# A change to a kernel

A Trainium2 kernel in Tile for eight cores. Each change is traced through the code before it is run; then its result is given, and at the end why.

## The inputs

From the reference program:

~~~python
kernel_name = 'mk_prb_d1_jaxref_r8_8176f8'
~~~

The reference program's inputs, by name, type and shape, before any split over the cores:

~~~text
L0_attn_h: bfloat16 [4, 512, 128]
L0_attn_Wq: bfloat16 [128, 1024]
L0_attn_Wk: bfloat16 [128, 1024]
L0_attn_Wv: bfloat16 [128, 1024]
L0_attn_Wo: bfloat16 [1024, 128]
L0_attn_gamma: bfloat16 [128]
L0_attn_beta: bfloat16 [128]
L0_ffn_router_w: bfloat16 [8, 128]
L0_ffn_gate_w: bfloat16 [8, 128, 256]
L0_ffn_gate_b: bfloat16 [8, 256]
L0_ffn_up_w: bfloat16 [8, 128, 256]
L0_ffn_up_b: bfloat16 [8, 256]
L0_ffn_down_w: bfloat16 [8, 256, 128]
L0_ffn_down_b: bfloat16 [8, 128]
~~~

## The kernel

This version passes the check below.

~~~python
import math
from concourse import bass, mybir
from concourse.libnrt import (
    PhysicalAddress,
    get_dma_mask_from_physical,
    logical_to_physical_core_id,
)
FP32 = mybir.dt.float32
BF16 = mybir.dt.bfloat16
U32 = mybir.dt.uint32
ACT = mybir.ActivationFunctionType
OP = mybir.AluOpType
AX = mybir.AxisListType
CORES = 8
P = 128
D = 128
NH = 8
DH = 64
TOK = 512
NE = 8
LN_EPS = 1e-5
SCALE = 1.0 / math.sqrt(DH)
def input_shard_spec():
    return {
        "L0_attn_h": (("core_a", "core_b"), None, None),
        "L0_attn_Wq": (None, "hbm"),
        "L0_attn_Wk": (None, "hbm"),
        "L0_attn_Wv": (None, "hbm"),
        "L0_attn_Wo": ("hbm", None),
    }
def _peer(arm, rank):
    logical = arm.logical - arm.logical % CORES + rank
    phys = logical_to_physical_core_id(logical, arm.node_id_4, trn_type="TRN2")
    return PhysicalAddress.from_phys(phys), get_dma_mask_from_physical(arm.pa.phys, phys)
def kernel(tc, ins, outs):
    from contextlib import ExitStack
    nc = tc.nc
    h = ins["L0_attn_h"]
    out = outs[0]
    groups = [list(range(CORES))]
    pid = nc.sync.partition_id()
    with ExitStack() as ctx:
        cp = ctx.enter_context(tc.sbuf_pool(name="const", bufs=1))
        wp = ctx.enter_context(tc.sbuf_pool(name="work", bufs=3))
        big = ctx.enter_context(tc.psum_pool(name="big", bufs=3))
        sm = ctx.enter_context(tc.psum_pool(name="sm", bufs=2))
        x = cp.tile([P, 4, D], BF16, name="x")
        half = pid % 2
        nc.sync.dma_start(
            out=x[:, 0:2, :], in_=h[0, bass.ds(half * 256, 256), :].rearrange("(p n) d -> p n d", n=2)
        )
        nc.sync.dma_start(
            out=x[:, 2:4, :],
            in_=h[0, bass.ds(256 - half * 256, 256), :].rearrange("(p n) d -> p n d", n=2),
        )
        wk = cp.tile([P, 512], BF16, name="wk")
        wq = cp.tile([P, 512], BF16, name="wq")
        wv = cp.tile([P, 512], BF16, name="wv")
        wo = cp.tile([P, 4, D], BF16, name="wo")
        nc.scalar.dma_start(out=wk[:], in_=ins["L0_attn_Wk"][:, :])
        nc.scalar.dma_start(out=wq[:], in_=ins["L0_attn_Wq"][:, :])
        nc.sync.dma_start(out=wv[:], in_=ins["L0_attn_Wv"][:, :])
        rw = cp.tile([NE, D], BF16, name="rw")
        nc.sync.dma_start(out=rw[:], in_=ins["L0_ffn_router_w"][:, :])
        gw = cp.tile([P, NE, 256], BF16, name="gw")
        uw = cp.tile([P, NE, 256], BF16, name="uw")
        dw = cp.tile([P, NE, 2, D], BF16, name="dw")
        gb = cp.tile([P, NE, 2], BF16, name="gb")
        ub = cp.tile([P, NE, 2], BF16, name="ub")
        db = cp.tile([NE, D], BF16, name="db")
        gam = cp.tile([P, D], BF16, name="gam")
        bet = cp.tile([P, D], BF16, name="bet")
        nc.sync.dma_start(out=gw[:], in_=ins["L0_ffn_gate_w"].rearrange("e d f -> d e f"))
        nc.sync.dma_start(out=uw[:], in_=ins["L0_ffn_up_w"].rearrange("e d f -> d e f"))
        nc.sync.dma_start(out=dw[:], in_=ins["L0_ffn_down_w"].rearrange("e (p c) d -> p e c d", c=2))
        nc.sync.dma_start(out=wo[:], in_=ins["L0_attn_Wo"].rearrange("(c p) d -> p c d", p=P))
        with nc.allow_non_contiguous_dma(reason="bias columns"):
            nc.sync.dma_start(out=gb[:], in_=ins["L0_ffn_gate_b"].rearrange("e (p c) -> p e c", c=2))
            nc.sync.dma_start(out=ub[:], in_=ins["L0_ffn_up_b"].rearrange("e (p c) -> p e c", c=2))
        nc.sync.dma_start(out=db[:], in_=ins["L0_ffn_down_b"][:, :])
        nc.sync.dma_start(out=gam[:], in_=ins["L0_attn_gamma"][:].partition_broadcast(P))
        nc.sync.dma_start(out=bet[:], in_=ins["L0_attn_beta"][:].partition_broadcast(P))
        nc.scalar.preload_act_table_set("natural_log_exp_and_others")
        eps = cp.tile([P, 1], FP32, name="eps")
        nc.vector.memset(eps[:], LN_EPS)
        mhalf = cp.tile([P, 2], FP32, name="mhalf")
        nc.vector.memset(mhalf[:], -0.5)
        ident = cp.tile([P, P], BF16, name="ident")
        identf = cp.tile([P, P], FP32, name="identf")
        ones = cp.tile([P, P], BF16, name="ones")
        nc.gpsimd.memset(ones[:], 1.0)
        nc.gpsimd.memset(ident[:], 0.0)
        nc.gpsimd.affine_select(
            out=ident[:], in_=ident[:], compare_op=OP.not_equal, fill=1.0, base=0,
            pattern=[[-1, P]], channel_multiplier=1,
        )
        nc.gpsimd.tensor_copy(identf[:], ident[:])
        iota = cp.tile([P, 2, NE], FP32, name="iota")
        for e in range(NE):
            nc.gpsimd.memset(iota[:, :, e], float(e))
        vaug = cp.tile([P, 4, NH, DH + 1], BF16, name="vaug")
        nc.gpsimd.memset(vaug[:, :, :, DH : DH + 1], 1.0)
        recv = cp.tile([P, CORES, 2 * D], BF16, name="recv")
        nc.gpsimd.memset(recv[:], 0.0)
        prcv = cp.tile([P, 2, D], BF16, name="prcv")
        st = cp.tile([P, 4, 6], FP32, name="st")
        mv = cp.tile([P, 4, 2], FP32, name="mv")
        rstd = cp.tile([P, 4], FP32, name="rstd")
        negm = cp.tile([P, 4], FP32, name="negm")
        xn = cp.tile([P, 4, D], BF16, name="xn")
        xnT = cp.tile([P, TOK], BF16, name="xnT")
        for hf in range(2):
            for t in (2 * hf, 2 * hf + 1):
                nc.vector.bn_stats(st[:, t, :], x[:, t, :])
                nc.vector.bn_aggr(mv[:, t, :], st[:, t, :])
            ts = slice(2 * hf, 2 * hf + 2)
            nc.scalar.activation(rstd[:, ts], mv[:, ts, 1], ACT.Ln, bias=eps[:, 0:1])
            nc.scalar.activation(rstd[:, ts], rstd[:, ts], ACT.Exp, scale=-0.5)
            for t in (2 * hf, 2 * hf + 1):
                nc.vector.tensor_scalar(
                    xn[:, t, :], x[:, t, :], mv[:, t, 0:1], rstd[:, t : t + 1], OP.subtract, OP.mult
                )
            pt = sm.tile([P, 256], BF16, name="sm")
            for k, t in enumerate((2 * hf, 2 * hf + 1)):
                nc.tensor.transpose(pt[:, k * P : (k + 1) * P], xn[:, t, :], ident[:])
            nc.vector.tensor_copy(xnT[:, hf * 256 : (hf + 1) * 256], pt[:])
        qT = cp.tile([P, 4, TOK], BF16, name="qT")
        kT = cp.tile([P, 4, TOK], BF16, name="kT")
        for c in range(4):
            pq = big.tile([P, 2, TOK], FP32, name="big")
            nc.tensor.matmul(pq[:, 0, :], lhsT=wk[:, c * P : (c + 1) * P], rhs=xnT[:], start=True, stop=True)
            nc.tensor.matmul(pq[:, 1, :], lhsT=wq[:, c * P : (c + 1) * P], rhs=xnT[:], start=True, stop=True)
            nc.vector.tensor_copy(kT[:, c, :], pq[:, 0, :])
            nc.vector.tensor_copy(qT[:, c, :], pq[:, 1, :])
        for t2 in range(2):
            pv = big.tile([P, 2, TOK], FP32, name="big")
            for k in range(2):
                t = 2 * t2 + k
                nc.tensor.matmul(pv[:, k, :], lhsT=xnT[:, t * P : (t + 1) * P], rhs=wv[:], start=True, stop=True)
                nc.vector.tensor_copy(
                    vaug[:, t, :, 0:DH], pv[:, k, :].rearrange("p (n d) -> p n d", n=NH)
                )
        rwT = cp.tile([P, NE], BF16, name="rwT")
        pr = sm.tile([P, NE], BF16, name="sm")
        nc.tensor.transpose(pr[:], rw[:], ident[0:NE, 0:NE])
        nc.vector.tensor_copy(rwT[:], pr[:])
        xT = cp.tile([P, 256], BF16, name="xT")
        pxt = sm.tile([P, 256], BF16, name="sm")
        for t in range(2):
            nc.tensor.transpose(pxt[:, t * P : (t + 1) * P], x[:, t, :], ident[:])
        nc.vector.tensor_copy(xT[:], pxt[:])
        pl = sm.tile([P, 3, NE], FP32, name="sm")
        nc.tensor.matmul(pl[:, 2, :], lhsT=ones[:], rhs=rwT[:], start=True, stop=True)
        for t in range(2):
            nc.tensor.matmul(pl[:, t, :], lhsT=xT[:, t * P : (t + 1) * P], rhs=rwT[:], start=True, stop=True)
        raw = cp.tile([P, 3, NE], FP32, name="raw")
        nc.vector.tensor_copy(raw[:], pl[:])
        nc.vector.tensor_scalar_mul(negm[:], mv[:, :, 0], -1.0)
        lg = cp.tile([P, 2, NE], FP32, name="lg")
        top = cp.tile([P, 2, 8], FP32, name="top")
        idx = cp.tile([P, 2, 8], U32, name="idx")
        idxf = cp.tile([P, 2, 2], FP32, name="idxf")
        nb = cp.tile([P, 2], FP32, name="nb")
        ex = cp.tile([P, 2, NE], FP32, name="ex")
        zs = cp.tile([P, 2], FP32, name="zs")
        m0 = cp.tile([P, 2, NE], FP32, name="m0")
        m1 = cp.tile([P, 2, NE], FP32, name="m1")
        pe = cp.tile([P, 2, NE], FP32, name="pe")
        ss = cp.tile([P, 2], FP32, name="ss")
        for t in range(2):
            nc.vector.scalar_tensor_tensor(
                lg[:, t, :], raw[:, 2, :], negm[:, t : t + 1], raw[:, t, :], OP.mult, OP.add
            )
            nc.vector.max(top[:, t, :], lg[:, t, :])
            nc.vector.max_index(idx[:, t, :], top[:, t, :], lg[:, t, :])
        nc.vector.scalar_tensor_tensor(nb[:], top[:, :, 0], -1.0, rstd[:, 0:2], OP.mult, OP.mult)
        for t in range(2):
            nc.scalar.activation(
                ex[:, t, :], lg[:, t, :], ACT.Exp, bias=nb[:, t : t + 1], scale=rstd[:, t : t + 1],
                accum_out=zs[:, t : t + 1],
            )
        nc.vector.tensor_copy(idxf[:], idx[:, :, 0:2])
        nc.vector.tensor_tensor(m0[:], iota[:], idxf[:, :, 0:1].to_broadcast([P, 2, NE]), OP.is_equal)
        nc.vector.tensor_tensor(m1[:], iota[:], idxf[:, :, 1:2].to_broadcast([P, 2, NE]), OP.is_equal)
        nc.vector.tensor_add(m0[:], m0[:], m1[:])
        nc.vector.tensor_mul(pe[:], ex[:], m0[:])
        nc.vector.reduce_sum(ss[:], pe[:], axis=AX.X)
        nc.vector.scalar_tensor_tensor(ss[:], zs[:], 1e-9, ss[:], OP.mult, OP.add)
        nc.vector.reciprocal(ss[:], ss[:])
        nc.vector.tensor_mul(pe[:], pe[:], ss[:].unsqueeze(2).to_broadcast([P, 2, NE]))
        peT = cp.tile([NE, 256], BF16, name="peT")
        ppt = sm.tile([NE, 256], FP32, name="sm")
        for t in range(2):
            nc.tensor.transpose(ppt[:, t * P : (t + 1) * P], pe[:, t, :], identf[:])
        nc.vector.tensor_copy(peT[:], ppt[:])
        at = cp.tile([P, 4, NH * DH], BF16, name="at")
        atT = cp.tile([P, 4, TOK], BF16, name="atT")
        rinv = cp.tile([P, NH, 4], FP32, name="rinv")
        for c in range(4):
            pt_c = cp.tile([P, 4, 2, TOK], BF16, name=f"pt{c}")
            for jc in range(4):
                ps = big.tile([P, 2, TOK], FP32, name="big")
                for k in range(2):
                    r = slice(k * DH, (k + 1) * DH)
                    nc.tensor.matmul(
                        ps[:, k, :], lhsT=kT[r, c, jc * P : (jc + 1) * P], rhs=qT[r, c, :],
                        start=True, stop=True,
                    )
                nc.scalar.activation(pt_c[:, jc, :, :], ps[:], ACT.Exp, scale=SCALE)
            for k in range(2):
                n = 2 * c + k
                po = sm.tile([P, 4, DH + 1], FP32, name="sm")
                for it in range(4):
                    for jc in range(4):
                        nc.tensor.matmul(
                            po[:, it, :], lhsT=pt_c[:, jc, k, it * P : (it + 1) * P], rhs=vaug[:, jc, n, :],
                            start=jc == 0, stop=jc == 3,
                        )
                nc.vector.reciprocal(rinv[:, n, :], po[:, :, DH])
                nc.vector.tensor_mul(
                    at[:, :, n * DH : (n + 1) * DH], po[:, :, 0:DH],
                    rinv[:, n, :].unsqueeze(2).to_broadcast([P, 4, DH]),
                )
            pa = sm.tile([P, TOK], BF16, name="sm")
            for it in range(4):
                nc.tensor.transpose(pa[:, it * P : (it + 1) * P], at[:, it, c * P : (c + 1) * P], ident[:])
            nc.vector.tensor_copy(atT[:, c, :], pa[:])
        pw = sm.tile([P, 4, D], FP32, name="sm")
        for it in (2, 3, 0, 1):
            for c in range(4):
                nc.tensor.matmul(
                    pw[:, it, :], lhsT=atT[:, c, it * P : (it + 1) * P], rhs=wo[:, c, :],
                    start=c == 0, stop=c == 3,
                )
        psend = cp.tile([P, 2, D], BF16, name="psend")
        y = cp.tile([P, 2, D], FP32, name="y")
        nc.vector.tensor_copy(psend[:], pw[:, 2:4, :])
        nc.vector.tensor_add(y[:], pw[:, 0:2, :], xn[:, 0:2, :])
        with tc.collective(replica_groups=groups, shared_outs=[prcv[:], recv[:]], sems=2) as cc:
            s_pair, s_all = cc.sems
            for arm in tc.SwitchCoreId([mybir.EngineType.Pool], n=512):
                rank = arm.logical % CORES
                pa_, mask = _peer(arm, rank ^ 1)
                cc.remote_dma(
                    prcv[:], psend[:], remote_sem=s_pair, pid=pa_.pnc, routing_id=pa_.rid, dma_engine_mask=mask
                )
            cc.wait_inc(s_pair, 16, acquire=[prcv[:]])
            gbf = cp.tile([P, NE, 2], FP32, name="gbf")
            ubf = cp.tile([P, NE, 2], FP32, name="ubf")
            nc.gpsimd.tensor_copy(gbf[:], gb[:])
            nc.gpsimd.tensor_copy(ubf[:], ub[:])
            hT = cp.tile([P, NE, 2, 256], BF16, name="hT")
            for e in range(NE):
                pg = big.tile([P, 2, 2, 256], FP32, name="big")
                for c in range(2):
                    nc.tensor.matmul(
                        pg[:, 0, c, :], lhsT=gw[:, e, c::2], rhs=xnT[:, 0:256], start=True, stop=True
                    )
                for c in range(2):
                    nc.tensor.matmul(
                        pg[:, 1, c, :], lhsT=uw[:, e, c::2], rhs=xnT[:, 0:256], start=True, stop=True
                    )
                sg = wp.tile([P, 2, 256], BF16, name="sg")
                for c in range(2):
                    nc.scalar.activation(sg[:, c, :], pg[:, 0, c, :], ACT.Silu, bias=gbf[:, e, c : c + 1])
                    nc.vector.scalar_tensor_tensor(
                        hT[:, e, c, :], pg[:, 1, c, :], ubf[:, e, c : c + 1], sg[:, c, :], OP.add, OP.mult
                    )
            ffn = cp.tile([P, 2, D], FP32, name="ffn")
            for t in range(2):
                pb = sm.tile([P, D], FP32, name="sm")
                nc.tensor.matmul(pb[:], lhsT=peT[:, t * P : (t + 1) * P], rhs=db[:], start=True, stop=True)
                nc.vector.tensor_add(ffn[:, t, :], pb[:], x[:, t, :])
                pd = big.tile([P, NE, D], FP32, name="big")
                for e in range(NE):
                    for c in range(2):
                        nc.tensor.matmul(
                            pd[:, e, :], lhsT=hT[:, e, c, t * P : (t + 1) * P], rhs=dw[:, e, c, :],
                            start=c == 0, stop=c == 1,
                        )
                for e in range(NE):
                    nc.vector.scalar_tensor_tensor(
                        ffn[:, t, :], pd[:, e, :], pe[:, t, e : e + 1], ffn[:, t, :], OP.mult, OP.add
                    )
            res = cp.tile([P, 2, D], BF16, name="res")
            nc.vector.tensor_add(y[:], y[:], prcv[:])
            st2 = cp.tile([P, 2, 6], FP32, name="st2")
            mv2 = cp.tile([P, 2, 2], FP32, name="mv2")
            rs2 = cp.tile([P, 2], FP32, name="rs2")
            for t in range(2):
                nc.vector.bn_stats(st2[:, t, :], y[:, t, :])
                nc.vector.bn_aggr(mv2[:, t, :], st2[:, t, :])
            nc.vector.tensor_scalar_add(rs2[:], mv2[:, :, 1], LN_EPS)
            nc.gpsimd.tensor_tensor(rs2[:], rs2[:], mhalf[:], OP.pow)
            for t in range(2):
                nc.gpsimd.tensor_add(ffn[:, t, :], ffn[:, t, :], bet[:])
                nc.vector.scalar_tensor_tensor(
                    y[:, t, :], y[:, t, :], mv2[:, t, 0:1], gam[:], OP.subtract, OP.mult
                )
                nc.vector.scalar_tensor_tensor(
                    res[:, t, :], y[:, t, :], rs2[:, t : t + 1], ffn[:, t, :], OP.mult, OP.add
                )
            for arm in tc.SwitchCoreId([mybir.EngineType.Pool], n=512):
                rank = arm.logical % CORES
                if rank == 0:
                    cc.wait_inc(s_all, 16 * 3 + 8 * 4, acquire=[recv[:]])
                else:
                    pa_, mask = _peer(arm, 0)
                    cc.remote_dma(
                        recv[:, rank, :], res[:].rearrange("p n d -> p (n d)"), remote_sem=s_all,
                        pid=pa_.pnc, routing_id=pa_.rid, dma_engine_mask=mask,
                    )
        rows = out[:, :, :].flatten_outer_dims().rearrange("(r p n) d -> p r (n d)", p=P, n=2)
        nc.scalar.dma_start(out=rows[:, 0, :], in_=res[:].rearrange("p n d -> p (n d)"))
        nc.sync.dma_start(out=rows[:, 1:CORES, :], in_=recv[:, 1:CORES, :])
~~~

## The check

Each version is built for the chip and then run in the instruction-level simulator with its race detector on. The run must end, and the outputs must be finite and agree with the reference within bounds. A version can fail by a data race, a semaphore race, a deadlock, NaN or inf, wrong values, a read of memory that it has not written, or a refusal by the build. The simulator fills memory that was never written with NaN and refuses most reads of bytes that still belong to an earlier tile. Tile gives a tile its slot at its first write; tiles of one tag take their slots in the order in which the code first writes them, while other ready work may be reordered; a deadlock over slots is found when the kernel is built. The race detector takes semaphore waits and drains, with what follows from them, as order. Queue order serves between TensorE's matmuls and transposes, except in the row-tile case below; on another engine it does not order a compute instruction's write after an earlier compute instruction's read, whatever the distance. It also counts as data races, when nothing orders them, two engines on one PSUM bank and 32-partition quadrant, reads included; two matmuls from different row tiles of one tiling mode into one bank and quadrant; and two Pool instructions in which different Q7 cores both read or both write the same 16 partitions, the cores being counted from each operand's start partition. A wait on an engine's compute instruction covers its earlier compute instructions. Most reads of SBUF or PSUM bytes last written under another tensor's name are refused, padding included.

## Change 1, to the kernel above

~~~diff
--- before.py
+++ after.py
@@ -19,6 +19,7 @@
 TOK = 512
 NE = 8
 LN_EPS = 1e-5
+WARM = 9
 SCALE = 1.0 / math.sqrt(DH)
 def input_shard_spec():
     return {
@@ -38,27 +39,23 @@
     h = ins["L0_attn_h"]
     out = outs[0]
     groups = [list(range(CORES))]
-    pid = nc.sync.partition_id()
     with ExitStack() as ctx:
         cp = ctx.enter_context(tc.sbuf_pool(name="const", bufs=1))
         wp = ctx.enter_context(tc.sbuf_pool(name="work", bufs=3))
+        dp = ctx.enter_context(tc.tile_pool(name="dram", bufs=1, space=bass.MemoryType.DRAM))
         big = ctx.enter_context(tc.psum_pool(name="big", bufs=3))
         sm = ctx.enter_context(tc.psum_pool(name="sm", bufs=2))
         x = cp.tile([P, 4, D], BF16, name="x")
-        half = pid % 2
         nc.sync.dma_start(
-            out=x[:, 0:2, :], in_=h[0, bass.ds(half * 256, 256), :].rearrange("(p n) d -> p n d", n=2)
-        )
-        nc.sync.dma_start(
-            out=x[:, 2:4, :],
-            in_=h[0, bass.ds(256 - half * 256, 256), :].rearrange("(p n) d -> p n d", n=2),
+            out=x[:].rearrange("p (f n) d -> p f (n d)", n=2),
+            in_=h[0, :, :].rearrange("(f p n) d -> p f (n d)", f=2, n=2),
         )
         wk = cp.tile([P, 512], BF16, name="wk")
         wq = cp.tile([P, 512], BF16, name="wq")
         wv = cp.tile([P, 512], BF16, name="wv")
         wo = cp.tile([P, 4, D], BF16, name="wo")
-        nc.scalar.dma_start(out=wk[:], in_=ins["L0_attn_Wk"][:, :])
-        nc.scalar.dma_start(out=wq[:], in_=ins["L0_attn_Wq"][:, :])
+        nc.sync.dma_start(out=wk[:], in_=ins["L0_attn_Wk"][:, :])
+        nc.sync.dma_start(out=wq[:], in_=ins["L0_attn_Wq"][:, :])
         nc.sync.dma_start(out=wv[:], in_=ins["L0_attn_Wv"][:, :])
         rw = cp.tile([NE, D], BF16, name="rw")
         nc.sync.dma_start(out=rw[:], in_=ins["L0_ffn_router_w"][:, :])
@@ -66,73 +63,157 @@
         uw = cp.tile([P, NE, 256], BF16, name="uw")
         dw = cp.tile([P, NE, 2, D], BF16, name="dw")
         gb = cp.tile([P, NE, 2], BF16, name="gb")
-        ub = cp.tile([P, NE, 2], BF16, name="ub")
+        ub = cp.tile([NE, 256], BF16, name="ub")
         db = cp.tile([NE, D], BF16, name="db")
         gam = cp.tile([P, D], BF16, name="gam")
         bet = cp.tile([P, D], BF16, name="bet")
+        nc.sync.dma_start(out=wo[:], in_=ins["L0_attn_Wo"].rearrange("(c p) d -> p c d", p=P))
         nc.sync.dma_start(out=gw[:], in_=ins["L0_ffn_gate_w"].rearrange("e d f -> d e f"))
         nc.sync.dma_start(out=uw[:], in_=ins["L0_ffn_up_w"].rearrange("e d f -> d e f"))
-        nc.sync.dma_start(out=dw[:], in_=ins["L0_ffn_down_w"].rearrange("e (p c) d -> p e c d", c=2))
-        nc.sync.dma_start(out=wo[:], in_=ins["L0_attn_Wo"].rearrange("(c p) d -> p c d", p=P))
+        nc.sync.dma_start(out=ub[:], in_=ins["L0_ffn_up_b"][:, :])
+        nc.sync.dma_start(out=db[:], in_=ins["L0_ffn_down_b"][:, :])
         with nc.allow_non_contiguous_dma(reason="bias columns"):
             nc.sync.dma_start(out=gb[:], in_=ins["L0_ffn_gate_b"].rearrange("e (p c) -> p e c", c=2))
-            nc.sync.dma_start(out=ub[:], in_=ins["L0_ffn_up_b"].rearrange("e (p c) -> p e c", c=2))
-        nc.sync.dma_start(out=db[:], in_=ins["L0_ffn_down_b"][:, :])
+        nc.sync.dma_start(out=dw[:], in_=ins["L0_ffn_down_w"].rearrange("e (p c) d -> p e c d", c=2))
         nc.sync.dma_start(out=gam[:], in_=ins["L0_attn_gamma"][:].partition_broadcast(P))
         nc.sync.dma_start(out=bet[:], in_=ins["L0_attn_beta"][:].partition_broadcast(P))
         nc.scalar.preload_act_table_set("natural_log_exp_and_others")
+        ones = cp.tile([P, TOK], BF16, name="ones")
+        nc.vector.memset(ones[:], 1.0)
         eps = cp.tile([P, 1], FP32, name="eps")
         nc.vector.memset(eps[:], LN_EPS)
+        ident = cp.tile([P, P], BF16, name="ident")
+        identf = cp.tile([P, P], FP32, name="identf")
+        nc.gpsimd.affine_select(
+            out=ident[:], in_=ones[:, 0:P], compare_op=OP.is_equal, fill=0.0, base=0,
+            pattern=[[-1, P]], channel_multiplier=1,
+        )
+        hp = nc.gpsimd.partition_id() % 2
+        hv = nc.vector.partition_id() % 2
         mhalf = cp.tile([P, 2], FP32, name="mhalf")
         nc.vector.memset(mhalf[:], -0.5)
-        ident = cp.tile([P, P], BF16, name="ident")
-        identf = cp.tile([P, P], FP32, name="identf")
-        ones = cp.tile([P, P], BF16, name="ones")
-        nc.gpsimd.memset(ones[:], 1.0)
-        nc.gpsimd.memset(ident[:], 0.0)
-        nc.gpsimd.affine_select(
-            out=ident[:], in_=ident[:], compare_op=OP.not_equal, fill=1.0, base=0,
-            pattern=[[-1, P]], channel_multiplier=1,
-        )
         nc.gpsimd.tensor_copy(identf[:], ident[:])
+        vaug = cp.tile([P, 4, NH, DH + 1], BF16, name="vaug")
+        nc.gpsimd.memset(vaug[:, :, :, DH : DH + 1], 1.0)
         iota = cp.tile([P, 2, NE], FP32, name="iota")
         for e in range(NE):
             nc.gpsimd.memset(iota[:, :, e], float(e))
-        vaug = cp.tile([P, 4, NH, DH + 1], BF16, name="vaug")
-        nc.gpsimd.memset(vaug[:, :, :, DH : DH + 1], 1.0)
         recv = cp.tile([P, CORES, 2 * D], BF16, name="recv")
-        nc.gpsimd.memset(recv[:], 0.0)
         prcv = cp.tile([P, 2, D], BF16, name="prcv")
+        warm = big.tile([P, 2, TOK], FP32, name="big")
+        for _ in range(WARM):
+            nc.tensor.matmul(warm[:, 0, :], lhsT=ones[:, 0:P], rhs=ones[:], start=True, stop=True)
         st = cp.tile([P, 4, 6], FP32, name="st")
-        mv = cp.tile([P, 4, 2], FP32, name="mv")
-        rstd = cp.tile([P, 4], FP32, name="rstd")
-        negm = cp.tile([P, 4], FP32, name="negm")
+        mv = cp.tile([P, 4, 3], FP32, name="mv")
         xn = cp.tile([P, 4, D], BF16, name="xn")
         xnT = cp.tile([P, TOK], BF16, name="xnT")
         for hf in range(2):
             for t in (2 * hf, 2 * hf + 1):
                 nc.vector.bn_stats(st[:, t, :], x[:, t, :])
-                nc.vector.bn_aggr(mv[:, t, :], st[:, t, :])
+                nc.vector.bn_aggr(mv[:, t, 0:2], st[:, t, :])
             ts = slice(2 * hf, 2 * hf + 2)
-            nc.scalar.activation(rstd[:, ts], mv[:, ts, 1], ACT.Ln, bias=eps[:, 0:1])
-            nc.scalar.activation(rstd[:, ts], rstd[:, ts], ACT.Exp, scale=-0.5)
+            nc.scalar.activation(mv[:, ts, 2], mv[:, ts, 1], ACT.Ln, bias=eps[:, 0:1])
+            nc.scalar.activation(mv[:, ts, 2], mv[:, ts, 2], ACT.Exp, scale=-0.5)
+        for hf in range(2):
             for t in (2 * hf, 2 * hf + 1):
                 nc.vector.tensor_scalar(
-                    xn[:, t, :], x[:, t, :], mv[:, t, 0:1], rstd[:, t : t + 1], OP.subtract, OP.mult
+                    xn[:, t, :], x[:, t, :], mv[:, t, 0:1], mv[:, t, 2:3], OP.subtract, OP.mult
                 )
             pt = sm.tile([P, 256], BF16, name="sm")
             for k, t in enumerate((2 * hf, 2 * hf + 1)):
                 nc.tensor.transpose(pt[:, k * P : (k + 1) * P], xn[:, t, :], ident[:])
-            nc.vector.tensor_copy(xnT[:, hf * 256 : (hf + 1) * 256], pt[:])
+            if hf == 0:
+                nc.scalar.copy(xnT[:, hf * 256 : (hf + 1) * 256], pt[:])
+            else:
+                nc.vector.tensor_copy(xnT[:, hf * 256 : (hf + 1) * 256], pt[:])
+        xo = cp.tile([P, 2, D], BF16, name="xo")
+        mvo = cp.tile([P, 2, 3], FP32, name="mvo")
+        xno = cp.tile([P, 2, D], BF16, name="xno")
+        xnTo = cp.tile([P, 256], BF16, name="xnTo")
+        nc.gpsimd.tensor_copy(xo[:], x[:, bass.ds(hp * 2, 2), :])
+        nc.gpsimd.tensor_copy(mvo[:], mv[:, bass.ds(hp * 2, 2), :])
+        nc.gpsimd.tensor_copy(xnTo[:], xnT[:, bass.ds(hp * 256, 256)])
+        nc.gpsimd.tensor_copy(xno[:], xn[:, bass.ds(hp * 2, 2), :])
+        rwT = cp.tile([P, NE], BF16, name="rwT")
+        xT = cp.tile([P, 256], BF16, name="xT")
+        raw = cp.tile([P, 3, NE], FP32, name="raw")
+        lg = cp.tile([P, 2, NE], FP32, name="lg")
+        top = cp.tile([P, 2, 8], FP32, name="top")
+        idx = cp.tile([P, 2, 8], U32, name="idx")
+        idxf = cp.tile([P, 2, 2], FP32, name="idxf")
+        ex = cp.tile([P, 2, NE], FP32, name="ex")
+        zs = cp.tile([P, 2], FP32, name="zs")
+        m0 = cp.tile([P, 2, NE], FP32, name="m0")
+        m1 = cp.tile([P, 2, NE], FP32, name="m1")
+        pe = cp.tile([P, 2, NE], FP32, name="pe")
+        ss = cp.tile([P, 2], FP32, name="ss")
+        peT = cp.tile([NE, 256], BF16, name="peT")
+        pdr = dp.tile([NE, 256], BF16, name="pdr")
+        pbc = cp.tile([P, NE, 256], BF16, name="pbc")
+        psel = cp.tile([NE, NE, 256], BF16, name="psel")
+        xnp = cp.tile([P, NE, 256], BF16, name="xnp")
+        def bc(ap):
+            return ap.unsqueeze(2).to_broadcast([P, 2, NE])
+        def router_logits():
+            pr = sm.tile([P, NE], BF16, name="sm")
+            nc.tensor.transpose(pr[:], rw[:], ident[0:NE, 0:NE])
+            nc.vector.tensor_copy(rwT[:], pr[:])
+            pxt = sm.tile([P, 256], BF16, name="sm")
+            for t in range(2):
+                nc.tensor.transpose(pxt[:, t * P : (t + 1) * P], xo[:, t, :], ident[:])
+            nc.vector.tensor_copy(xT[:], pxt[:])
+            pl = sm.tile([P, 3, NE], FP32, name="sm")
+            nc.tensor.matmul(pl[:, 2, :], lhsT=ones[:, 0:P], rhs=rwT[:], start=True, stop=True)
+            for t in range(2):
+                nc.tensor.matmul(pl[:, t, :], lhsT=xT[:, t * P : (t + 1) * P], rhs=rwT[:], start=True, stop=True)
+            nc.vector.tensor_copy(raw[:], pl[:])
+        def router_probs():
+            nc.gpsimd.tensor_tensor(m0[:], raw[:, 2:3, :].to_broadcast([P, 2, NE]), bc(mvo[:, :, 0]), OP.mult)
+            nc.gpsimd.tensor_tensor(lg[:], raw[:, 0:2, :], m0[:], OP.subtract)
+            for t in range(2):
+                nc.vector.max(top[:, t, :], lg[:, t, :])
+                nc.vector.max_index(idx[:, t, :], top[:, t, :], lg[:, t, :])
+            nc.vector.tensor_copy(idxf[:], idx[:, :, 0:2])
+            nc.gpsimd.tensor_tensor(lg[:], lg[:], bc(top[:, :, 0]), OP.subtract)
+            nc.gpsimd.tensor_tensor(lg[:], lg[:], bc(mvo[:, :, 2]), OP.mult)
+            nc.scalar.activation(ex[:], lg[:], ACT.Exp)
+            nc.vector.tensor_tensor(m0[:], iota[:], idxf[:, :, 0:1].to_broadcast([P, 2, NE]), OP.is_equal)
+            nc.vector.tensor_tensor(m1[:], iota[:], idxf[:, :, 1:2].to_broadcast([P, 2, NE]), OP.is_equal)
+            nc.gpsimd.tensor_tensor(m0[:], m0[:], m1[:], OP.add)
+            nc.gpsimd.tensor_tensor(pe[:], ex[:], m0[:], OP.mult)
+            nc.vector.reduce_sum(zs[:], ex[:], axis=AX.X)
+            nc.vector.reduce_sum(ss[:], pe[:], axis=AX.X)
+            nc.vector.scalar_tensor_tensor(ss[:], zs[:], 1e-9, ss[:], OP.mult, OP.add)
+            nc.vector.reciprocal(ss[:], ss[:])
+            nc.gpsimd.tensor_tensor(pe[:], pe[:], bc(ss[:]), OP.mult)
+            ppt = sm.tile([NE, 256], FP32, name="sm")
+            for t in range(2):
+                nc.tensor.transpose(ppt[:, t * P : (t + 1) * P], pe[:, t, :], identf[:])
+            nc.vector.tensor_copy(peT[:], ppt[:])
+            nc.sync.dma_start(out=pdr[:], in_=peT[:])
+            nc.sync.dma_start(
+                out=pbc[:].rearrange("p e t -> p (e t)"),
+                in_=pdr[:].rearrange("e t -> (e t)").partition_broadcast(P),
+            )
+            for e in range(NE):
+                nc.gpsimd.tensor_tensor(xnp[:, e, :], xnTo[:], pbc[:, e, :], OP.mult)
+                nc.gpsimd.tensor_scalar(psel[:, e, :], peT[:], identf[0:NE, e : e + 1], None, OP.mult)
         qT = cp.tile([P, 4, TOK], BF16, name="qT")
         kT = cp.tile([P, 4, TOK], BF16, name="kT")
-        for c in range(4):
+        at = cp.tile([P, 4, NH * DH], BF16, name="at")
+        atT = cp.tile([P, 4, TOK], BF16, name="atT")
+        rinv = cp.tile([P, NH, 4], FP32, name="rinv")
+        pts = [cp.tile([P, 4, 2, TOK], BF16, name=f"pt{c}") for c in range(4)]
+        def qk(c):
             pq = big.tile([P, 2, TOK], FP32, name="big")
             nc.tensor.matmul(pq[:, 0, :], lhsT=wk[:, c * P : (c + 1) * P], rhs=xnT[:], start=True, stop=True)
             nc.tensor.matmul(pq[:, 1, :], lhsT=wq[:, c * P : (c + 1) * P], rhs=xnT[:], start=True, stop=True)
-            nc.vector.tensor_copy(kT[:, c, :], pq[:, 0, :])
+            if c == 0:
+                nc.scalar.copy(kT[:, c, :], pq[:, 0, :])
+            else:
+                nc.vector.tensor_copy(kT[:, c, :], pq[:, 0, :])
             nc.vector.tensor_copy(qT[:, c, :], pq[:, 1, :])
-        for t2 in range(2):
+        def vproj(t2):
             pv = big.tile([P, 2, TOK], FP32, name="big")
             for k in range(2):
                 t = 2 * t2 + k
@@ -140,93 +221,72 @@
                 nc.vector.tensor_copy(
                     vaug[:, t, :, 0:DH], pv[:, k, :].rearrange("p (n d) -> p n d", n=NH)
                 )
-        rwT = cp.tile([P, NE], BF16, name="rwT")
-        pr = sm.tile([P, NE], BF16, name="sm")
-        nc.tensor.transpose(pr[:], rw[:], ident[0:NE, 0:NE])
-        nc.vector.tensor_copy(rwT[:], pr[:])
-        xT = cp.tile([P, 256], BF16, name="xT")
-        pxt = sm.tile([P, 256], BF16, name="sm")
-        for t in range(2):
-            nc.tensor.transpose(pxt[:, t * P : (t + 1) * P], x[:, t, :], ident[:])
-        nc.vector.tensor_copy(xT[:], pxt[:])
-        pl = sm.tile([P, 3, NE], FP32, name="sm")
-        nc.tensor.matmul(pl[:, 2, :], lhsT=ones[:], rhs=rwT[:], start=True, stop=True)
-        for t in range(2):
-            nc.tensor.matmul(pl[:, t, :], lhsT=xT[:, t * P : (t + 1) * P], rhs=rwT[:], start=True, stop=True)
-        raw = cp.tile([P, 3, NE], FP32, name="raw")
-        nc.vector.tensor_copy(raw[:], pl[:])
-        nc.vector.tensor_scalar_mul(negm[:], mv[:, :, 0], -1.0)
-        lg = cp.tile([P, 2, NE], FP32, name="lg")
-        top = cp.tile([P, 2, 8], FP32, name="top")
-        idx = cp.tile([P, 2, 8], U32, name="idx")
-        idxf = cp.tile([P, 2, 2], FP32, name="idxf")
-        nb = cp.tile([P, 2], FP32, name="nb")
-        ex = cp.tile([P, 2, NE], FP32, name="ex")
-        zs = cp.tile([P, 2], FP32, name="zs")
-        m0 = cp.tile([P, 2, NE], FP32, name="m0")
-        m1 = cp.tile([P, 2, NE], FP32, name="m1")
-        pe = cp.tile([P, 2, NE], FP32, name="pe")
-        ss = cp.tile([P, 2], FP32, name="ss")
-        for t in range(2):
-            nc.vector.scalar_tensor_tensor(
-                lg[:, t, :], raw[:, 2, :], negm[:, t : t + 1], raw[:, t, :], OP.mult, OP.add
+        def scores(c, jc):
+            ps = big.tile([P, 2, TOK], FP32, name="big")
+            for k in range(2):
+                r = slice(k * DH, (k + 1) * DH)
+                nc.tensor.matmul(
+                    ps[:, k, :], lhsT=kT[r, c, jc * P : (jc + 1) * P], rhs=qT[r, c, :],
+                    start=True, stop=True,
+                )
+            nc.scalar.activation(pts[c][:, jc, :, :], ps[:], ACT.Exp, scale=SCALE)
+        def pvmul(n):
+            c, k = divmod(n, 2)
+            po = sm.tile([P, 4, DH + 1], FP32, name="sm")
+            for it in range(4):
+                for jc in range(4):
+                    nc.tensor.matmul(
+                        po[:, it, :], lhsT=pts[c][:, jc, k, it * P : (it + 1) * P], rhs=vaug[:, jc, n, :],
+                        start=jc == 0, stop=jc == 3,
+                    )
+            nc.vector.reciprocal(rinv[:, n, :], po[:, :, DH])
+            nc.vector.tensor_mul(
+                at[:, :, n * DH : (n + 1) * DH], po[:, :, 0:DH],
+                rinv[:, n, :].unsqueeze(2).to_broadcast([P, 4, DH]),
             )
-            nc.vector.max(top[:, t, :], lg[:, t, :])
-            nc.vector.max_index(idx[:, t, :], top[:, t, :], lg[:, t, :])
-        nc.vector.scalar_tensor_tensor(nb[:], top[:, :, 0], -1.0, rstd[:, 0:2], OP.mult, OP.mult)
-        for t in range(2):
-            nc.scalar.activation(
-                ex[:, t, :], lg[:, t, :], ACT.Exp, bias=nb[:, t : t + 1], scale=rstd[:, t : t + 1],
-                accum_out=zs[:, t : t + 1],
-            )
-        nc.vector.tensor_copy(idxf[:], idx[:, :, 0:2])
-        nc.vector.tensor_tensor(m0[:], iota[:], idxf[:, :, 0:1].to_broadcast([P, 2, NE]), OP.is_equal)
-        nc.vector.tensor_tensor(m1[:], iota[:], idxf[:, :, 1:2].to_broadcast([P, 2, NE]), OP.is_equal)
-        nc.vector.tensor_add(m0[:], m0[:], m1[:])
-        nc.vector.tensor_mul(pe[:], ex[:], m0[:])
-        nc.vector.reduce_sum(ss[:], pe[:], axis=AX.X)
-        nc.vector.scalar_tensor_tensor(ss[:], zs[:], 1e-9, ss[:], OP.mult, OP.add)
-        nc.vector.reciprocal(ss[:], ss[:])
-        nc.vector.tensor_mul(pe[:], pe[:], ss[:].unsqueeze(2).to_broadcast([P, 2, NE]))
-        peT = cp.tile([NE, 256], BF16, name="peT")
-        ppt = sm.tile([NE, 256], FP32, name="sm")
-        for t in range(2):
-            nc.tensor.transpose(ppt[:, t * P : (t + 1) * P], pe[:, t, :], identf[:])
-        nc.vector.tensor_copy(peT[:], ppt[:])
-        at = cp.tile([P, 4, NH * DH], BF16, name="at")
-        atT = cp.tile([P, 4, TOK], BF16, name="atT")
-        rinv = cp.tile([P, NH, 4], FP32, name="rinv")
-        for c in range(4):
-            pt_c = cp.tile([P, 4, 2, TOK], BF16, name=f"pt{c}")
-            for jc in range(4):
-                ps = big.tile([P, 2, TOK], FP32, name="big")
-                for k in range(2):
-                    r = slice(k * DH, (k + 1) * DH)
-                    nc.tensor.matmul(
-                        ps[:, k, :], lhsT=kT[r, c, jc * P : (jc + 1) * P], rhs=qT[r, c, :],
-                        start=True, stop=True,
-                    )
-                nc.scalar.activation(pt_c[:, jc, :, :], ps[:], ACT.Exp, scale=SCALE)
-            for k in range(2):
-                n = 2 * c + k
-                po = sm.tile([P, 4, DH + 1], FP32, name="sm")
-                for it in range(4):
-                    for jc in range(4):
-                        nc.tensor.matmul(
-                            po[:, it, :], lhsT=pt_c[:, jc, k, it * P : (it + 1) * P], rhs=vaug[:, jc, n, :],
-                            start=jc == 0, stop=jc == 3,
-                        )
-                nc.vector.reciprocal(rinv[:, n, :], po[:, :, DH])
-                nc.vector.tensor_mul(
-                    at[:, :, n * DH : (n + 1) * DH], po[:, :, 0:DH],
-                    rinv[:, n, :].unsqueeze(2).to_broadcast([P, 4, DH]),
-                )
+        def turn(c):
             pa = sm.tile([P, TOK], BF16, name="sm")
             for it in range(4):
                 nc.tensor.transpose(pa[:, it * P : (it + 1) * P], at[:, it, c * P : (c + 1) * P], ident[:])
             nc.vector.tensor_copy(atT[:, c, :], pa[:])
+        qk(0)
+        scores(0, 0)
+        qk(1)
+        scores(0, 1)
+        scores(0, 2)
+        vproj(0)
+        scores(0, 3)
+        scores(1, 0)
+        vproj(1)
+        router_logits()
+        scores(1, 1)
+        scores(1, 2)
+        qk(2)
+        router_probs()
+        scores(1, 3)
+        scores(2, 0)
+        pvmul(0)
+        scores(2, 1)
+        pvmul(1)
+        qk(3)
+        turn(0)
+        scores(2, 2)
+        pvmul(2)
+        scores(2, 3)
+        pvmul(3)
+        scores(3, 0)
+        turn(1)
+        scores(3, 1)
+        pvmul(4)
+        scores(3, 2)
+        pvmul(5)
+        scores(3, 3)
+        turn(2)
+        pvmul(6)
+        pvmul(7)
+        turn(3)
         pw = sm.tile([P, 4, D], FP32, name="sm")
-        for it in (2, 3, 0, 1):
+        for it in range(4):
             for c in range(4):
                 nc.tensor.matmul(
                     pw[:, it, :], lhsT=atT[:, c, it * P : (it + 1) * P], rhs=wo[:, c, :],
@@ -234,8 +294,8 @@
                 )
         psend = cp.tile([P, 2, D], BF16, name="psend")
         y = cp.tile([P, 2, D], FP32, name="y")
-        nc.vector.tensor_copy(psend[:], pw[:, 2:4, :])
-        nc.vector.tensor_add(y[:], pw[:, 0:2, :], xn[:, 0:2, :])
+        nc.vector.tensor_copy(psend[:], pw[:, bass.ds(2 - hv * 2, 2), :])
+        nc.vector.tensor_add(y[:], pw[:, bass.ds(hv * 2, 2), :], xno[:])
         with tc.collective(replica_groups=groups, shared_outs=[prcv[:], recv[:]], sems=2) as cc:
             s_pair, s_all = cc.sems
             for arm in tc.SwitchCoreId([mybir.EngineType.Pool], n=512):
@@ -246,42 +306,37 @@
                 )
             cc.wait_inc(s_pair, 16, acquire=[prcv[:]])
             gbf = cp.tile([P, NE, 2], FP32, name="gbf")
-            ubf = cp.tile([P, NE, 2], FP32, name="ubf")
             nc.gpsimd.tensor_copy(gbf[:], gb[:])
-            nc.gpsimd.tensor_copy(ubf[:], ub[:])
             hT = cp.tile([P, NE, 2, 256], BF16, name="hT")
-            for e in range(NE):
+            pd = sm.tile([P, 2, D], FP32, name="sm")
+            def gate_up(e):
                 pg = big.tile([P, 2, 2, 256], FP32, name="big")
                 for c in range(2):
-                    nc.tensor.matmul(
-                        pg[:, 0, c, :], lhsT=gw[:, e, c::2], rhs=xnT[:, 0:256], start=True, stop=True
-                    )
+                    nc.tensor.matmul(pg[:, 0, c, :], lhsT=gw[:, e, c::2], rhs=xnTo[:], start=True, stop=True)
                 for c in range(2):
-                    nc.tensor.matmul(
-                        pg[:, 1, c, :], lhsT=uw[:, e, c::2], rhs=xnT[:, 0:256], start=True, stop=True
-                    )
+                    nc.tensor.matmul(pg[:, 1, c, :], lhsT=uw[:, e, c::2], rhs=xnp[:, e, :], start=True, stop=False)
+                    nc.tensor.matmul(pg[:, 1, c, :], lhsT=ub[:, c::2], rhs=psel[:, e, :], start=False, stop=True)
                 sg = wp.tile([P, 2, 256], BF16, name="sg")
                 for c in range(2):
                     nc.scalar.activation(sg[:, c, :], pg[:, 0, c, :], ACT.Silu, bias=gbf[:, e, c : c + 1])
-                    nc.vector.scalar_tensor_tensor(
-                        hT[:, e, c, :], pg[:, 1, c, :], ubf[:, e, c : c + 1], sg[:, c, :], OP.add, OP.mult
-                    )
-            ffn = cp.tile([P, 2, D], FP32, name="ffn")
-            for t in range(2):
-                pb = sm.tile([P, D], FP32, name="sm")
-                nc.tensor.matmul(pb[:], lhsT=peT[:, t * P : (t + 1) * P], rhs=db[:], start=True, stop=True)
-                nc.vector.tensor_add(ffn[:, t, :], pb[:], x[:, t, :])
-                pd = big.tile([P, NE, D], FP32, name="big")
-                for e in range(NE):
+                nc.vector.tensor_mul(hT[:, e, :, :], pg[:, 1, :, :], sg[:])
+            def down(e):
+                for t in range(2):
                     for c in range(2):
                         nc.tensor.matmul(
-                            pd[:, e, :], lhsT=hT[:, e, c, t * P : (t + 1) * P], rhs=dw[:, e, c, :],
-                            start=c == 0, stop=c == 1,
+                            pd[:, t, :], lhsT=hT[:, e, c, t * P : (t + 1) * P], rhs=dw[:, e, c, :],
+                            start=False, stop=(e == NE - 1 and t == 1 and c == 1),
                         )
-                for e in range(NE):
-                    nc.vector.scalar_tensor_tensor(
-                        ffn[:, t, :], pd[:, e, :], pe[:, t, e : e + 1], ffn[:, t, :], OP.mult, OP.add
-                    )
+            for t in range(2):
+                nc.tensor.matmul(pd[:, t, :], lhsT=ident[:], rhs=xo[:, t, :], start=t == 0, stop=False)
+                nc.tensor.matmul(pd[:, t, :], lhsT=peT[:, t * P : (t + 1) * P], rhs=db[:], start=False, stop=False)
+                nc.tensor.matmul(pd[:, t, :], lhsT=ones[0:1, 0:P], rhs=bet[0:1, :], start=False, stop=False)
+            for e in range(NE):
+                gate_up(e)
+                if e >= 2:
+                    down(e - 2)
+            down(NE - 2)
+            down(NE - 1)
             res = cp.tile([P, 2, D], BF16, name="res")
             nc.vector.tensor_add(y[:], y[:], prcv[:])
             st2 = cp.tile([P, 2, 6], FP32, name="st2")
@@ -290,16 +345,14 @@
             for t in range(2):
                 nc.vector.bn_stats(st2[:, t, :], y[:, t, :])
                 nc.vector.bn_aggr(mv2[:, t, :], st2[:, t, :])
-            nc.vector.tensor_scalar_add(rs2[:], mv2[:, :, 1], LN_EPS)
+            nc.gpsimd.tensor_scalar(rs2[:], mv2[:, :, 1], LN_EPS, None, OP.add)
             nc.gpsimd.tensor_tensor(rs2[:], rs2[:], mhalf[:], OP.pow)
             for t in range(2):
-                nc.gpsimd.tensor_add(ffn[:, t, :], ffn[:, t, :], bet[:])
-                nc.vector.scalar_tensor_tensor(
-                    y[:, t, :], y[:, t, :], mv2[:, t, 0:1], gam[:], OP.subtract, OP.mult
-                )
-                nc.vector.scalar_tensor_tensor(
-                    res[:, t, :], y[:, t, :], rs2[:, t : t + 1], ffn[:, t, :], OP.mult, OP.add
-                )
+                nc.vector.tensor_scalar(
+                    y[:, t, :], y[:, t, :], mv2[:, t, 0:1], rs2[:, t : t + 1], OP.subtract, OP.mult
+                )
+            nc.gpsimd.tensor_tensor(y[:], y[:], gam[:].unsqueeze(1).to_broadcast([P, 2, D]), OP.mult)
+            nc.vector.tensor_add(res[:], y[:], pd[:])
             for arm in tc.SwitchCoreId([mybir.EngineType.Pool], n=512):
                 rank = arm.logical % CORES
                 if rank == 0:
~~~

### Trace

1. The diff, in order.
- `WARM = 9`; `pid` goes; a DRAM pool `dp` arrives.
- `x` is one DMA in global token order; `wk`, `wq` move to the sync queue; weight DMAs are reordered; `ub` becomes [8, 256].
- `ones` is [P, 512] from the vector engine; `ident` comes from one affine_select; `hp`, `hv` are core parities.
- `nc.gpsimd.memset(recv[:], 0.0)` is removed; a `warm` tile (tag big) gets nine matmuls.
- `mv` is [P, 4, 3] and holds rstd; `xo`, `mvo`, `xno`, `xnTo` are own-half copies.
- The router becomes two functions, with `pdr`, `pbc`, `psel`, `xnp`; attention is interleaved.
- `pw` is read at dynamic offsets.
- FFN: routing weights move before the up product, the up bias becomes a matmul, and `pd` (tag sm) accumulates everything.
- Tail: rs2 and the gamma product go to Pool; `res` adds `pd`. The final DMAs are unchanged.

2. Does the new `x` keep tokens right? Source `(f p n)` puts token 256f+2p+n at `x[p, 2f+n]`. An odd core has hp=1, so `xo` is x[:, 2:4], tokens 256..511, formerly its first half. Attention is consistent because K, V and Q share the order. With hv=0, `psend` takes pw[:, 2:4] and `y` takes 0:2; with hv=1 they take 0:2 and 2:4. Each sends the peer's tokens. The offsets stay within 4.

3. Is `ident` right? The select keeps `ones` where p-j==0 and fills 0 elsewhere, giving the identity. `ones` is written in full by the vector memset first, and Tile tracks that edge.

4. Are the own-half copies fully written at the source? `mv` columns 0:2 come from bn_aggr, column 2 from Ln then Exp for ts=0:2 and 2:4. `xnT` halves are written by scalar copy (hf=0) and vector copy (hf=1). All precede the Pool copies in code. Pool touches SBUF only, starting at partition 0, so the core-to-partition mapping never shifts.

5. Router arithmetic: `m0 = raw2*mean`, `lg = raw - m0` equals the old raw + negm*raw2. Max and max_index read `lg` before Pool rewrites it, a WAR that Tile orders. Exp((lg-top)*rstd) equals the old form, and reduce_sum gives `zs`. `pdr` is written by a DMA and read by another; the Trainium skill (DMA: Bandwidth & Descriptors) says the same queue does not order that pair, but Tile tracks the DRAM tile and waits on the completion. `pbc[p, e, t]` becomes pe[e, t].

6. Up-bias matmul: K=8, lhsT `ub[:, c::2]` is [8, 128], rhs `psel[:, e, :]` is peT[k, t]*I[k, e]. The sum is ub[e, 2m+c]*pe[e, t], matching the up product scaled through `xnp`. In `pg[:, 1]`, one 2 KiB bank, c=0 starts and accumulates, then c=1's start clears the bits, not the data, after c=0's group is complete. Values hold.

7. `pd` is [P, 2, 128] fp32, 1 KiB in one bank. t=0's first matmul has start=True and clears the bank in all four quadrants; t=1's first has start=False, finds clear bits and overwrites. All of e=0..7 then adds. This is the one-start idiom in the Trainium skill (PSUM — Partial Sum Buffer). K=8 and K=1 operands both start at partition 0, so no two different row tiles of one mode meet. `res = y + pd` has one PSUM input.

8. Slots: big 3*2 banks plus sm 2*1 banks is 8. `warm` has no reader and is released after matmul nine. Tag sm runs pt, pt, pr, pxt, pl, ppt, then po/pa, pw, pd. Is a scores tile stuck behind something needing a later one? scores(0,0) needs qk(0); scores(1,0) needs qk(1), issued before it; scores(2,0) needs qk(2); scores(3,0) needs qk(3). pvmul(0) needs pts[0] and both vproj calls, all earlier. turn(0) needs pvmul 0 and 1. turn(3) needs 6 and 7. `pd`, the last sm tile, needs the slot before `pw`'s, freed by the turn(3) copy. No cycle.

9. Tail: rs2 is computed on Pool from mv2, y is normalised, gam broadcast is applied, then pd is added; the same function as before. Only SBUF operands reach Pool. bet enters pd through the K=1 ones row. No fault.

10. Who writes `recv` now? The final line is `nc.sync.dma_start(out=rows[:, 1:CORES, :], in_=recv[:, 1:CORES, :])`, outside any core switch, so every core runs it. On rank 0, seven peers write recv[:, 1..7, :], and the unchanged wait `16 * 3 + 8 * 4` = 80 covers them. On rank 3, for example, the switch arm only sends to core 0; `_peer(arm, 0)` is the sole target and nobody writes rank 3's recv. The removed memset was its only writer there.

11. Does `shared_outs` supply bytes? `prcv` also has no memset, but each core's prcv receives a pair transfer of its full 512 B per partition before use. For recv it can establish the allocation, yet no printed line stores data on ranks 1 to 7. There the last DMA, whose destination is rows of `out`, reads 7*512 = 3584 B per partition of never-written SBUF, NaN in the simulator. The old kernel put zeros in those rows on such cores, evidently not a full reference answer there, so the comparison may look only at core 0. That leaves unsettled how strictly the others are policed.

12. Forecast: arithmetic, accumulation bits and slots hold. The one fault found is certain on every schedule on seven cores: the read of unwritten recv after the memset's removal. It should be met as an unwritten read, with NaN in the output as the alternative face. A pass remains possible only if such a copy on cores other than 0 goes unchecked.

Verdict before the run: it reads memory that it has not written, or goes out of bounds (chance of passing: 40 in 100).

### Result

The version read memory that it had not written, or went out of bounds.

~~~text
concourse.bass_interp.WorkerFailure: Worker process crashed during simulation: 3 (exit code 1), 4 (exit code 1)
Worker 3 raised RuntimeError: Attempt to read data for sbuf tensor recv_162 (id: 27) accessed memory that's uninitialized
(The other workers' errors are in this exception's `raised`, and on stderr.)
~~~

## Trying a fix

Step 10 found this fault: `recv_162` on workers 3 and 4 is the `recv` that the last sync DMA reads. The repair can supply local bytes on every core before the collective; the removed Pool memset does so without changing the final DMA.

~~~diff
--- before.py
+++ after.py
@@ -100,4 +100,5 @@
             nc.gpsimd.memset(iota[:, :, e], float(e))
         recv = cp.tile([P, CORES, 2 * D], BF16, name="recv")
+        nc.gpsimd.memset(recv[:], 0.0)
         prcv = cp.tile([P, 2, D], BF16, name="prcv")
         warm = big.tile([P, 2, TOK], FP32, name="big")
~~~

Every byte of `recv` is now written locally before the collective opens, as in the version that passed, and peers overwrite ranks 1 to 7 on core 0. No space is added, since the tile already existed. The message came from the last DMA, so most of the kernel had run; what it may still hide is a data race or a value error in the new router or the single `pd` accumulation. Chance of passing: 85 in 100.

The patched version passed the check.

The run confirms that defined bytes in `recv` close the fault; the patched version was not run on a chip. The patch cures it and gives up the removal of one Pool memset. The message prints the read of `recv_162` for worker 3 only; worker 4's own error is not printed. "on every core" is more than is needed: peers fill core 0's blocks 1 to 7. "so most of the kernel had run" does not follow from the DMA's place in the code. `recv[:, 1:CORES, :]` would suffice, since block 0 is unread.

## Why change 1 failed

A wait declared with `acquire=[recv[:]]` holds this core's later accesses of `recv` for a count, and the join pads the arms that announced less; neither stores data. A core's copy holds only what that core or a sender aimed at it wrote. Before the change the Pool memset gave ranks 1 to 7 defined zeros.

On a chip, core 0's rows would not depend on the memset, since all seven blocks it reads are overwritten. The other seven cores would copy leftover SBUF bytes into their `out` instead of zeros. Whether anyone uses those rows is not printed; the chip run is not run.

The trace in hindsight. The forecast before the first run was right. Step 10 decided it, by asking who writes `recv` on a rank other than 0. Step 8's order of the sm tiles holds: `pd` takes the slot that the turn(3) copy frees. Recounted: seven blocks of 512 bytes are 3584; 16 * 3 + 8 * 4 is 80; big takes 3 × 2 banks and sm 2, in all 8. Step 11 left open how cores other than 0 are judged: the result settles that their reads are checked, and the patched version, which passed, that zeros there are accepted. Of step 12's two forms the unwritten read came, not the NaN in the output. The pass of the patched version also bears out steps 5 to 7 on the router, the up bias and `pd`, as far as the check compares them.

To carry over. When a change removes a memset of a receive buffer, list for each rank who writes it before each read that this rank executes, since a remote send aimed at one core fills that core's copy only.
